# A change to a kernel

A Trainium2 kernel in raw Bass. Each change is traced through the code before it is run; then its result is given, and at the end why.

## The inputs

From the reference program:

~~~python
kernel_name = 'mk_decoder_preln_d2_seqx_r8_d2a8e2'
~~~

The reference program's inputs, by name, type and shape:

~~~text
x: float32 [16, 128, 128]
ctx_512: float32 [16, 120, 64]
L0_attn_W_in: float32 [128, 512]
L0_attn_W_delta: float32 [256, 256]
L0_attn_b_delta: float32 [256]
L0_attn_W_B: float32 [256, 16]
L0_attn_W_C: float32 [256, 16]
L0_attn_A_log: float32 [256, 16]
L0_attn_D_param: float32 [256]
L0_attn_W_out: float32 [256, 128]
L0_xattn_Wq: float32 [128, 128]
L0_xattn_bq: float32 [128]
L0_xattn_Wk: float32 [64, 128]
L0_xattn_bk: float32 [128]
L0_xattn_Wv: float32 [64, 128]
L0_xattn_bv: float32 [128]
L0_ffn_w_router: float32 [128, 8]
L0_ffn_w1: float32 [8, 128, 256]
L0_ffn_w3: float32 [8, 128, 256]
L0_ffn_w2: float32 [8, 256, 128]
L0_ffn_sw1: float32 [128, 256]
L0_ffn_sw3: float32 [128, 256]
L0_ffn_sw2: float32 [256, 128]
L1_attn_omega: float32 [1, 1, 256]
L1_attn_Win: float32 [512, 128]
L1_attn_Wl: float32 [256, 256]
L1_attn_bl: float32 [256]
L1_attn_Wv: float32 [256, 256]
L1_attn_bv: float32 [256]
L1_attn_Wout: float32 [128, 256]
L1_xattn_Wq: float32 [128, 128]
L1_xattn_bq: float32 [128]
L1_xattn_Wk: float32 [64, 128]
L1_xattn_bk: float32 [128]
L1_xattn_Wv: float32 [64, 128]
L1_xattn_bv: float32 [128]
L1_xattn_Wo: float32 [128, 128]
L1_xattn_bo: float32 [128]
L1_ffn_gate_wi: float32 [128, 512]
L1_ffn_gate_bi: float32 [512]
L1_ffn_gate_wo: float32 [512, 128]
L1_ffn_gate_bo: float32 [128]
L1_ffn_exp_wi: float32 [8, 128, 512]
L1_ffn_exp_bi: float32 [8, 512]
L1_ffn_exp_wo: float32 [8, 512, 128]
L1_ffn_exp_bo: float32 [8, 128]
~~~

## The kernel

This version passes the check below. Parts that the changes do not touch are left out, as marked.

~~~python
import numpy as np
import concourse.bass as bass
from concourse import mybir
from contextlib import ExitStack
F32 = mybir.dt.float32
BF16 = mybir.dt.bfloat16
ALU = mybir.AluOpType
ACT = mybir.ActivationFunctionType
AX = mybir.AxisListType
P = 128
B, T, D = 16, 128, 128
N = B * T
GB = 4
NG = B // GB
GT = GB * T
DI = 256
HI = DI // P
NS = 16
LK, DC = 120, 64
E = 8
H0 = 256
M0 = H0 // P
H1 = 512
M1 = H1 // P
NH, DK = 16, 8
HQ = 4
EPS = 1e-5
SELU_L = 1.0507009873554805
SELU_A = 1.6732632423543772
SELU_LA = SELU_L * SELU_A
NLN = 6
UR = 8
def decoder_program(nc, a, out):
    with ExitStack() as ctx:
        def sb(name, shape, dt=F32):
            return ctx.enter_context(nc.sbuf_tensor(name, shape, dt))
        def sem(name):
            return ctx.enter_context(nc.semaphore(name))
        ps = ctx.enter_context(nc.psum_tensor("ps", [P, 8, GT], F32))
        X = sb("X", [P, B, D])
        LN = sb("LN", [P, 2, N])
        xn = LN[:, 0, :].rearrange("p (b d) -> p b d", b=B)
        xnT = LN[:, 1, :]
        G = sb("G", [P, 6, HI, N])
        R = sb("R", [P, 4, 2, 2 * GT])
        stats = sb("stats", [P, B, 6])
        mv = sb("mv", [P, B, 2])
        rstd = sb("rstd", [P, B])
        mhalf = sb("mhalf", [P, B])
        ident = sb("ident", [P, P])
        ones = sb("ones", [P, P])
        sel = sb("sel", [3 * 32, 32, P], BF16)
        bc3 = sb("bc3", [3 * 32, N], BF16)
        hmask = sb("hmask", [P, HQ])
# ... lines 55 to 60 left out
        small = sb("small", [P, 4, B])
# ... lines 62 to 67 left out
        sdot = sb("sdot", [P, B])
        acc = sb("acc", [P, B])
# ... lines 70 to 81 left out
        ):
            w[name] = sb("w_" + name, shape)
        ew0 = sb("ew0", [P, 2, 3, M0 * P])
        ew1 = R[:, 0, :, :].rearrange("p s (w n) -> p s w n", w=2)
        S = {}
        for name in (
            "x_in", "w_mamba", "w_ctx", "w_lru", "w_att", "w_gate", "w_e0a", "w_e0b", "w_e1a", "w_e1b", "out_sent",
# ... lines 89 to 93 left out
            "rt_mm", "rt_sub", "rt_exp", "rt_cw", "up_mm", "silu0", "hid0", "down0", "res0",
            "xz_mm", "xz_ev", "l_mm", "l_ev", "v2_mm", "v2_ev", "lam_done", "z_silu", "sq_done", "vv_mm", "vv_read", "nb_done",
            "w_done", "dots_in", "vl_done", "r_dot", "r_s", "r_r", "r_acc", "r_g", "r_h", "r_lm", "g1_ready", "d_out", "d_res",
            "hq_mm", "hq_ev", "hk_mm", "hk_ev", "hv_mm", "hv_ev", "hs_mm", "hs_sub", "hs_exp", "ht_mm", "ht_ev", "ho_mm",
            "ho_norm", "hoT_mm", "hoT_ev", "hw_mm", "hw_res",
            "gu_mm", "g_act", "g_hid", "gl_mm", "gl_cw", "wt_mm", "wt_ev", "eb_mm", "eb_res",
            "up1_mm", "act1", "hid1", "down1", "res1", "coef_done", "coef_sp", "omega_ln",
        ):
            S[name] = sem(name)
        class Chain:
            def __init__(self, eng, s):
                self.eng, self.s, self.n = eng, s, 0
            def __call__(self, ins):
                self.n += 1
                ins.then_inc(self.s, 1)
                self.eng.wait_ge(self.s, self.n)
        block = ctx.enter_context(nc.Block())
        gcols = lambda g: slice(g * GT, (g + 1) * GT)
        gb = lambda g: slice(g * GB, (g + 1) * GB)
        GBUF = lambda i: G[:, i, :, :]
# ... lines 114 to 134 left out
        rvv = R[:, 3, :, :].rearrange("p s n -> p (s n)")
        col = lambda t, k: (t - k % 4) * (B // 4)
        sq = LN
        q1T = G[:, 0, 0, :]
        kb = G[:, 1:3, :, :].rearrange("p g h n -> p (g h n)")[:, 0:B * HQ * LK].rearrange(
            "p (b j k) -> p b j k", b=B, j=HQ)
        k1T = G[:, 0, 1, 0:B * LK].rearrange("p (b k) -> p b k", b=B)
        va = G[:, 3, :, :].rearrange("p h n -> p (h n)")[:, 0:B * NH * (DK + 1)].rearrange(
            "p (b h d) -> p b h d", b=B, h=NH)
        p1 = G[:, 4, 0, 0:NH * LK].rearrange("p (h k) -> p h k", h=NH)
        e1 = G[:, 4, 1, 0:NH * LK].rearrange("p (h k) -> p h k", h=NH)
        p1T = G[:, 5, 0, :].rearrange("p (h q) -> p h q", h=NH)
        o1 = G[:, 5, 1, 0:P]
        o1T = G[:, 5, 1, P:2 * P]
        o1r = G[:, 5, 1, 2 * P:2 * P + NH]
        def bank(i, n=1):
            return ps[:, i:i + n, :]
        @block.sync
        def _(sp):
            for g in range(NG):
                sp.dma_start(X[:, gb(g), :], a["x"].rearrange("b t d -> t b d")[:, gb(g), :]).then_inc(S["x_in"], 16)
            half = lambda ap: ap.rearrange("(k p) n -> p k n", p=P)
            row = lambda ap: ap.rearrange("(o n) -> o n", o=1)
            tiles = lambda ap: ap.rearrange("p (m n) -> p m n", n=P)
            def load(s, pairs):
                for name, src in pairs:
                    sp.dma_start(w[name][:], src).then_inc(S[s], 16)
            load("w_mamba", (("W_in", tiles(a["W_in"])), ("W_delta", half(a["W_delta"])), ("b_delta", a["b_delta"]),
                             ("W_BC", half(a["W_BC"])), ("A_log", half(a["A_log"])), ("D_param", a["D_param"]),
                             ("W_out", half(a["W_out"])), ("omega", a["omega"])))
            load("w_ctx", (("ctxT", a["ctxT"]), ("Wq0", a["Wq0"]), ("bq0", a["bq0"]), ("Wk0", a["Wk0"]),
                           ("Wv0", a["Wv0"]), ("router0", a["router0"])))
            load("w_lru", (("Win1", tiles(a["Win1"])), ("Wl", half(a["Wl"])), ("bl", a["bl"]),
                           ("Wv", half(a["Wv"])), ("bv", a["bv"]), ("Wout1", half(a["Wout1"]))))
            load("w_att", (("Wq1", a["Wq1"]), ("bq1", a["bq1"]), ("Wk1", a["Wk1"]), ("Wv1", a["Wv1"]),
                           ("Wo1", a["Wo1"]), ("bo1", row(a["bo1"]))))
            load("w_gate", (("gate_wi", tiles(a["gate_wi"])), ("gate_bi", a["gate_bi"]),
                            ("gate_wo", half(a["gate_wo"])), ("gate_bo", row(a["gate_bo"])),
                            ("exp_bi", a["exp_bi"]), ("exp_bo", a["exp_bo"])))
            def expert0(slot, s, w1, w3, w2):
                sp.dma_start(ew0[:, slot, 0, :], w1).then_inc(S[s], 16)
                sp.dma_start(ew0[:, slot, 1, :], w3).then_inc(S[s], 16)
                sp.dma_start(ew0[:, slot, 2, :].rearrange("p (m n) -> p m n", m=M0), half(w2)).then_inc(S[s], 16)
            expert0(0, "w_e0a", a["w1"][0], a["w3"][0], a["w2"][0])
            expert0(1, "w_e0b", a["w1"][1], a["w3"][1], a["w2"][1])
            for e in range(2, E + 1):
                sp.wait_ge(S["down0"], NG * (e - 1))
                if e < E:
                    expert0(e % 2, "w_e0b" if e % 2 else "w_e0a", a["w1"][e], a["w3"][e], a["w2"][e])
                else:
                    expert0(0, "w_e0a", a["sw1"], a["sw3"], a["sw2"])
            def expert1(slot, s, e):
                sp.dma_start(ew1[:, slot, 0, :], a["exp_wi"][e]).then_inc(S[s], 16)
                sp.dma_start(ew1[:, slot, 1, :].rearrange("p (m n) -> p m n", m=M1), half(a["exp_wo"][e])).then_inc(S[s], 16)
            sp.wait_ge(S["y_gated"], NG)
            for e in range(E):
                if e >= 2:
                    sp.wait_ge(S["down1"], NG * (e - 1))
                expert1(e % 2, "w_e1b" if e % 2 else "w_e1a", e)
            for g in range(NG):
                sp.wait_ge(S["res1"], NG * (E - 1) + g + 1)
                sp.dma_start(out.rearrange("b t d -> t b d")[:, gb(g), :], X[:, gb(g), :]).then_inc(S["out_sent"], 16)
            sp.wait_ge(S["out_sent"], 16 * NG)
        @block.gpsimd
        def _(pool):
            step = Chain(pool, S["pool_step"])
            gp = nc.gpsimd
            def rstd_of_ln(i):
                pool.wait_ge(S["ln_stats"], i + 1)
                gp.tensor_tensor(rstd[:], small[:, 0, :], mhalf[:], ALU.pow).then_inc(S["ln_rstd"], 1)
# ... lines 205 to 227 left out
            for g in range(NG):
                pool.wait_ge(S["dl_done"], 2 * g + 2)
                for n in range(NS):
                    i, j = g * NS + n, n % 2
                    pool.wait_ge(S["b_copied"], i + 1)
                    if i >= 2:
                        pool.wait_ge(S["scanned"], i - 1)
                    gp.tensor_tensor(
                        dBu[:, j, :].rearrange("p (h n) -> p h n", h=HI), duT[:, :, gcols(g)],
                        Bsb[:, j:j + 1, :].broadcast_to([P, HI, GT]), ALU.mult).then_inc(S["drive"], 1)
            step(gp.memset(nones[:], -1.0))
            for i in range(1, 4):
                rstd_of_ln(i)
            tok = lambda buf, g: buf[:, :, gcols(g)].rearrange("p h (b t) -> p h b t", b=GB)
            for g in range(NG):
                for buf, src, ready in ((vb, nb, "vv_read"), (vw, ww, "w_done")):
                    pool.wait_ge(S[ready], g + 1)
                    if buf is vb:
                        pool.wait_ge(S["nb_done"], g + 1)
                    gp.memset(tok(buf, g)[:, :, :, 0:1], 0.0)
                    gp.tensor_tensor(tok(buf, g)[:, :, :, 1:T], tok(vv, g)[:, :, :, 1:T], tok(src, g)[:, :, :, 0:T - 1],
                                     ALU.mult).then_inc(S["dots_in"], 1)
            at = lambda buf, t: buf.rearrange("p h (b t) -> p h b t", b=B)[:, :, :, bass.ds(t, 1)].rearrange("p h b o -> p h (b o)")
            def add_drive(t, k):
                pool.wait_ge(S["r_lm"], t)
                gp.tensor_tensor(grec[:, k % 2], lm[:, (k - 1) % 2, 0], at(nb, t), ALU.subtract).then_inc(S["r_g"], 1)
            with pool.Fori(0, T - 2 * UR + 1, UR) as t0:
                for k in range(1, UR + 1):
                    add_drive(t0 + k, k)
            for t in range(T - UR + 1, T):
                add_drive(t, t % UR)
            for i in range(4, NLN):
                rstd_of_ln(i)
        @block.scalar
        def _(act):
            sc = nc.scalar
            step = Chain(act, S["act_step"])
            def xnT_copy(i):
                for g in range(NG):
                    act.wait_ge(S["ln_tr"], i * NG + g + 1)
                    sc.copy(xnT[:, gcols(g)], bank(g)[:, 0, :]).then_inc(S["ln_xnT"], 1)
            act.wait_ge(S["w_mamba"], 16 * 8)
            step(sc.activation(negA[:].rearrange("p h n -> p (h n)"), w["A_log"][:].rearrange("p h n -> p (h n)"), ACT.Exp))
            step(sc.mul(negA[:].rearrange("p h n -> p (h n)"), negA[:].rearrange("p h n -> p (h n)"), -1.0))
            xnT_copy(0)
            for g in range(NG):
                for m in range(4):
                    act.wait_ge(S["in_mm"], 4 * g + m + 1)
                    dst = uT if m < HI else zT
                    sc.activation(dst[:, m % HI, gcols(g)], bank(4 + m)[:, 0, :], ACT.Silu).then_inc(S["in_silu"], 1)
            for g in range(NG):
                for m in range(HI):
                    act.wait_ge(S["dl_mm"], HI * g + m + 1)
                    sc.activation(tmpT[:, m, gcols(g)], bank(2 * (g % 2) + m)[:, 0, :], ACT.Abs,
                                  bias=w["b_delta"][:, m:m + 1]).then_inc(S["dl_abs"], 1)
            act.wait_ge(S["dl_abs"], HI * NG)
            step(sc.activation(tmpT[:], tmpT[:], ACT.Exp, scale=-1.0))
            sc.activation(tmpT[:], tmpT[:], ACT.Ln, bias=1.0).then_inc(S["dl_ln"], 1)
            def b_copy(i):
                act.wait_ge(S["b_bcast"], i + 1)
                if i >= 2:
                    act.wait_ge(S["drive"], i - 1)
                sc.copy(Bsb[:, i % 2, :], bank(4)[:, 0, :]).then_inc(S["b_copied"], 1)
# ... lines 291 to 320 left out
            for i in range((E + 1) * NG):
                for m in range(M0):
                    k = M0 * i + m
                    act.wait_ge(S["up_mm"], k + 1)
                    if i >= 2:
                        act.wait_ge(S["hid0"], k + 1 - 2 * M0)
                    sc.activation(sh[:, i % 2, m * GT:(m + 1) * GT], bank(m)[:, 0, :], ACT.Silu).then_inc(S["silu0"], 1)
            step(sc.activation(coef[:, 1, :], w["omega"][:], ACT.Abs))
            step(sc.activation(coef[:, 1, :], coef[:, 1, :], ACT.Exp, scale=-1.0))
            sc.activation(coef[:, 1, :], coef[:, 1, :], ACT.Ln, bias=1.0).then_inc(S["omega_ln"], 1)
            xnT_copy(3)
            act.wait_ge(S["coef_done"], 1)
            def xz_copy(g):
                for m in range(4):
                    act.wait_ge(S["xz_mm"], 4 * g + m + 1)
                    sc.copy((xi if m < HI else z1)[:, m % HI, gcols(g)], bank(4 + m)[:, 0, :]).then_inc(S["xz_ev"], 1)
            xz_copy(0)
            for g in range(NG):
# ... lines 339 to 347 left out
                        .then_inc(S["lam_done"], 1)
            for m in range(HI):
                sc.activation(z1[:, m, :], z1[:, m, :], ACT.Silu).then_inc(S["z_silu"], 1)
            xnT_copy(4)
            for g in range(NG):
                act.wait_ge(S["hq_mm"], g + 1)
                sc.activation(q1T[:, gcols(g)], bank(4 + g)[:, 0, :], ACT.Identity, bias=w["bq1"][:, 0:1]).then_inc(S["hq_ev"], 1)
            for g in range(NG):
                act.wait_ge(S["hv_mm"], g + 1)
                sc.copy(va[0:LK, gb(g), :, 0:DK],
                        bank(4 + g)[0:LK, 0, :].rearrange("p (b h d) -> p b h d", b=GB, h=NH)).then_inc(S["hv_ev"], 1)
            def head_out_copy(b):
                act.wait_ge(S["hoT_mm"], b + 1)
                if b >= 1:
                    act.wait_ge(S["hw_mm"], b)
                sc.copy(o1T, bank(7)[:, 0, 0:P]).then_inc(S["hoT_ev"], 1)
            for b in range(B):
                for q in range(2):
                    act.wait_ge(S["hs_sub"], 2 * b + q + 1)
                    if b >= 1:
                        act.wait_ge(S["ht_mm"], 2 * b - 1 + q)
                    sc.activation(e1[:, 8 * q:8 * q + 8, :], p1[:, 8 * q:8 * q + 8, :], ACT.Exp,
                                  scale=float(DK) ** -0.5).then_inc(S["hs_exp"], 1)
                for q in range(2):
                    act.wait_ge(S["ht_mm"], 2 * b + q + 1)
                    if b >= 1:
                        act.wait_ge(S["ho_mm"], b)
                    sc.copy(p1T[0:LK, 8 * q:8 * q + 8, :].rearrange("p (c h) q -> p c (h q)", c=2),
                            bank(4, 2)[0:LK, :, :]).then_inc(S["ht_ev"], 1)
                if b >= 1:
                    head_out_copy(b - 1)
            head_out_copy(B - 1)
            xnT_copy(5)
            def selu(i, slot, banks, lin_bias, exp_bias, mm_s, act_s):
                for m in range(M1):
                    act.wait_ge(S[mm_s], M1 * i + m + 1)
                    sc.activation(G[:, 0, slot, m * GT:(m + 1) * GT], banks[:, m, :], ACT.Exp, bias=exp_bias[m])
                    sc.activation(G[:, 1, slot, m * GT:(m + 1) * GT], banks[:, m, :], ACT.Relu, bias=lin_bias[m],
                                  scale=SELU_L).then_inc(S[act_s], 1)
            act.wait_ge(S["coef_sp"], 1)
            for g in range(NG):
# ... lines 389 to 400 left out
        def _(dve):
            v = nc.vector
            step = Chain(dve, S["dve_step"])
            def layer_norm(i):
                for b in range(B):
                    v.bn_stats(stats[:, b, :], X[:, b, :]) if b < B - 1 else step(v.bn_stats(stats[:, b, :], X[:, b, :]))
                for b in range(B):
                    v.bn_aggr(mv[:, b, :], stats[:, b, :]) if b < B - 1 else step(v.bn_aggr(mv[:, b, :], stats[:, b, :]))
                v.tensor_scalar(small[:, 0, :], mv[:, :, 1], EPS, None, ALU.add).then_inc(S["ln_stats"], 1)
                dve.wait_ge(S["ln_rstd"], i + 1)
                for b in range(B):
                    ins = v.tensor_scalar(xn[:, b, :], X[:, b, :], mv[:, b, 0:1], rstd[:, b:b + 1], ALU.subtract, ALU.mult)
                    if b % GB == GB - 1:
                        ins.then_inc(S["ln_xn"], 1)
# ... lines 415 to 506 left out
            def add_expert(i, cw, e, dn, rs):
                g = i % NG
                dve.wait_ge(S[dn], i + 1)
                for b in range(GB):
                    bi = g * GB + b
                    ins = v.scalar_tensor_tensor(X[:, bi, :], bank(4 + i % 2)[:, 0, b * D:(b + 1) * D], cw[:, bi, e:e + 1],
                                                 X[:, bi, :], ALU.mult, ALU.add)
                ins.then_inc(S[rs], 1)
# ... lines 515 to 533 left out
            def v_and_square(g):
                for m in range(HI):
                    dve.wait_ge(S["v2_mm"], HI * g + m + 1)
                    v.tensor_scalar(vv[:, m, gcols(g)], bank(2 - 2 * m)[:, 0, :], w["bv"][:, m:m + 1], None, ALU.add)\
                        .then_inc(S["v2_ev"], 1)
                dve.wait_ge(S["v2_ev"], HI * (g + 1))
                v.tensor_tensor(sq[:, :, gcols(g)], vv[:, :, gcols(g)], vv[:, :, gcols(g)], ALU.mult).then_inc(S["sq_done"], 1)
# ... lines 541 to 561 left out
            def to_next(t, k):
                src = lamvl.rearrange("p i h (b t) -> p i h b t", b=B)[:, :, :, :, bass.ds(t + 1, 1)]
                h = at(xi, t).unsqueeze(1).broadcast_to([P, 2, HI, B])
                return v.tensor_tensor(lm[:, k % 2], src.rearrange("p i h b o -> p i h (b o)"), h, ALU.mult)
            def advance(t, k, last=False):
                slot = lambda first: ps[:, first + k % 4, bass.ds(col(t, k), B)]
                dve.wait_ge(S["r_dot"], t)
                v.tensor_tensor(sdot[:], slot(0), acc[:], ALU.add).then_inc(S["r_s"], 1)
                dve.wait_ge(S["r_s"], t)
                v.tensor_tensor(rrec[:], at(ww, t), sdot[:].unsqueeze(1).broadcast_to([P, HI, B]), ALU.mult)\
                    .then_inc(S["r_r"], 1)
                if not last:
                    nxt = ps[:, 4 + (k + 1) % 4, bass.ds(col(t + 1, k + 1), B)]
                    v.tensor_tensor(acc[:], nxt, sdot[:], ALU.mult).then_inc(S["r_acc"], 1)
                dve.wait_ge(S["r_r"], t)
                dve.wait_ge(S["r_g"], t)
                v.tensor_tensor(at(xi, t), rrec[:], grec[:, k % 2], ALU.add).then_inc(S["r_h"], 1)
                if not last:
                    dve.wait_ge(S["r_h"], t)
                    to_next(t, k).then_inc(S["r_lm"], 1)
                    dve.wait_ge(S["r_acc"], t)
            dve.wait_ge(S["vl_done"], NG)
            step(v.memset(acc[:], 0.0))
# ... lines 585 to 592 left out
            for g in range(NG):
                v.tensor_tensor(nb[:, :, gcols(g)], xi[:, :, gcols(g)], z1[:, :, gcols(g)], ALU.mult).then_inc(S["g1_ready"], 1)
            for g in range(NG):
                dve.wait_ge(S["d_out"], g + 1)
                v.tensor_tensor(X[:, gb(g), :], X[:, gb(g), :], bank(g)[:, 0, :].rearrange("p (b d) -> p b d", b=GB),
                                ALU.add).then_inc(S["d_res"], 1)
            dve.wait_ge(S["d_res"], NG)
            layer_norm(4)
            for g in range(NG):
                dve.wait_ge(S["hk_mm"], g + 1)
                v.tensor_copy(k1T[:, gb(g), :], bank(g)[:, 0, 0:GB * LK].rearrange("p (b k) -> p b k", b=GB)).then_inc(S["hk_ev"], 1)
            dve.wait_ge(S["hk_ev"], NG)
            v.memset(va[0:LK, :, :, DK:DK + 1], 1.0).then_inc(S["hk_ev"], 1)
            for j in range(HQ):
                v.tensor_scalar(kb[:, :, j, :], k1T[:], hmask[:, j:j + 1], None, ALU.mult).then_inc(S["hk_ev"], 1)
            for b in range(B + 2):
                if b < B:
                    for q in range(2):
                        hh = slice(8 * q, 8 * q + 8)
                        dve.wait_ge(S["hs_mm"], 2 * b + q + 1)
                        sc2 = bank(2 * q, 2)[:, :, 0:HQ * LK].rearrange("p g (j k) -> p g j k", j=HQ)
                        step(v.tensor_reduce(small[:, 1, hh].rearrange("p (g j) -> p g j", j=HQ), sc2, AX.X, ALU.max))
                        if b >= 1:
                            dve.wait_ge(S["hs_exp"], 2 * b - 1 + q)
                        for r in range(2):
                            h4 = slice(8 * q + HQ * r, 8 * q + HQ * r + HQ)
                            ins = v.tensor_tensor(p1[:, h4, :], sc2[:, r],
                                                  small[:, 1, h4].unsqueeze(2).broadcast_to([P, HQ, LK]), ALU.subtract)
                        ins.then_inc(S["hs_sub"], 1)
                if 1 <= b <= B:
                    dve.wait_ge(S["ho_mm"], b)
                    po = bank(6)[:, 0, 0:NH * (DK + 1)].rearrange("p (h d) -> p h d", h=NH)
                    step(v.reciprocal(o1r, po[:, :, DK]))
                    if b >= 2:
                        dve.wait_ge(S["hoT_mm"], b - 1)
                    v.tensor_tensor(o1.rearrange("p (h d) -> p h d", h=NH), po[:, :, 0:DK],
                                    o1r.unsqueeze(2).broadcast_to([P, NH, DK]), ALU.mult).then_inc(S["ho_norm"], 1)
                if b >= 2:
                    c = b - 2
                    dve.wait_ge(S["hw_mm"], c + 1)
                    v.tensor_tensor(X[:, c, :], X[:, c, :], bank(7)[:, 0, P:2 * P], ALU.add).then_inc(S["hw_res"], 1)
            dve.wait_ge(S["hw_res"], B)
            layer_norm(5)
            dve.wait_ge(S["w_gate"], 16 * 6)
            v.tensor_scalar(ebs[:, 0, :], w["gate_bi"][:], SELU_L, None, ALU.mult)
            v.tensor_scalar(ebs[:, 1:, :], w["exp_bi"][:], SELU_L, None, ALU.mult).then_inc(S["coef_sp"], 1)
            def selu_sum(i, slot, a_s, h_s):
                dve.wait_ge(S[a_s], M1 * (i + 1))
                step(v.tensor_scalar(G[:, 0, slot, :], G[:, 0, slot, :], 1.0, 1.0, ALU.min, ALU.subtract))
                v.scalar_tensor_tensor(G[:, 2, slot, :], G[:, 0, slot, :], SELU_LA, G[:, 1, slot, :], ALU.mult,
                                       ALU.add).then_inc(S[h_s], 1)
            for g in range(NG):
                if g >= 2:
# ... lines 646 to 684 left out
        def _(pe):
            mm = nc.tensor.matmul
            def transpose_xn(i):
                for g in range(NG):
                    pe.wait_ge(S["ln_xn"], i * NG + g + 1)
                    for b in range(GB):
                        ins = nc.tensor.transpose(bank(g)[:, 0, b * T:(b + 1) * T], xn[:, g * GB + b, :], ident[:])
                    ins.then_inc(S["ln_tr"], 1)
            def down(i, ks, lhs, rhs, o, width=D):
                for b in range(GB):
                    for k in range(ks):
                        ins = mm(bank(o)[:, 0, b * width:(b + 1) * width], lhs(k, b), rhs(k), start=k == 0, stop=k == ks - 1)
                return ins
# ... lines 698 to 723 left out
            def broadcast(bank_i, r, g, s):
                mm(bank(bank_i)[:, 0, :], sel[:, r, :], bc3[:, gcols(g)],
                   start=True, stop=True).then_inc(S[s], 1)
            def b_ahead(n, g, i):
                pe.wait_ge(S["b_copied"], i + 2)
                broadcast(4, n, g, "b_bcast")
            def c_row(n, g, i):
                pe.wait_ge(S["hc"], i)
                broadcast(5, n + NS, g, "c_bcast")
            def y_sum(i, j, last=False):
                pe.wait_ge(S["hc"], i + 1)
                for m in range(HI):
                    ins = mm(bank(6 + m)[:, 0, :], ident[:], hC[:, j, m * GT:(m + 1) * GT], start=False, stop=last,
                             skip_group_check=True)
                ins.then_inc(S["y_acc"], 1)
# ... lines 739 to 820 left out
            def xz(g):
                pe.wait_ge(S["ln_xnT"], 3 * NG + g + 1)
                for m in range(4):
                    if g:
                        pe.wait_ge(S["xz_ev"], 4 * g - 3 + m)
                    mm(bank(4 + m)[:, 0, :], w["Win1"][:, m, :], xnT[:, gcols(g)], start=True, stop=True).then_inc(S["xz_mm"], 1)
            def lam_or_v(g, wt, banks, done, freed):
                for m in range(HI):
                    if freed[m][1] > 0:
                        pe.wait_ge(S[freed[m][0]], freed[m][1])
                    for k in range(HI):
                        ins = mm(bank(banks[m])[:, 0, :], wt[:, k, m * P:(m + 1) * P], xi[:, k, gcols(g)],
                                 start=k == 0, stop=k == HI - 1)
                    ins.then_inc(S[done], 1)
            def v_dot_v(g):
                pe.wait_ge(S["sq_done"], g + 1)
                if g:
                    pe.wait_ge(S["vv_read"], g)
                for k in range(HI):
                    ins = mm(bank(3)[:, 0, :], ones[:], sq[:, k, gcols(g)], start=k == 0, stop=k == HI - 1)
                ins.then_inc(S["vv_mm"], 1)
# ... lines 842 to 856 left out
            def dot(t, k):
                pe.wait_ge(S["r_lm"], t - 1)
                for h in range(HI):
                    ins = mm(ps[:, k % 4, bass.ds(col(t, k), B)], ones[:], lm[:, k % 2, 1, h, :], start=False, stop=h == HI - 1,
                             skip_group_check=True)
                ins.then_inc(S["r_dot"], 1)
# ... lines 863 to 867 left out
            for g in range(NG):
                pe.wait_ge(S["g1_ready"], g + 1)
                down(g, HI, lambda k, b: nb[:, k, (g * GB + b) * T:(g * GB + b + 1) * T], lambda k: w["Wout1"][:, k, :], g)\
                    .then_inc(S["d_out"], 1)
            transpose_xn(4)
            pe.wait_ge(S["w_att"], 16 * 6)
            for g in range(NG):
                pe.wait_ge(S["ln_xnT"], 4 * NG + g + 1)
                mm(bank(4 + g)[:, 0, :], w["Wq1"][:], xnT[:, gcols(g)], start=True, stop=True).then_inc(S["hq_mm"], 1)
            for g in range(NG):
                mm(bank(g)[:, 0, 0:GB * LK], w["Wk1"][:], w["ctxT"][:, gb(g), :].rearrange("p b k -> p (b k)"),
                   start=True, stop=True).then_inc(S["hk_mm"], 1)
            for g in range(NG):
                pe.wait_ge(S["hq_ev"], g + 1)
                for b in range(GB):
                    ins = mm(bank(4 + g)[0:LK, 0, b * D:(b + 1) * D], w["ctxT"][:, g * GB + b, :], w["Wv1"][:], start=True, stop=True)
                ins.then_inc(S["hv_mm"], 1)
            def head_scores(b, q):
                for r in range(2 * q, 2 * q + 2):
                    rows = slice(32 * r, 32 * r + 32)
                    ins = mm(bank(r)[:, 0, 0:HQ * LK], q1T[rows, b * T:(b + 1) * T],
                             kb[rows, b, :, :].rearrange("p j k -> p (j k)"), start=True, stop=True)
                ins.then_inc(S["hs_mm"], 1)
            def head_out_transpose(b):
                pe.wait_ge(S["ho_norm"], b + 1)
                if b:
                    pe.wait_ge(S["hw_res"], b)
                nc.tensor.transpose(bank(7)[:, 0, 0:P], o1, ident[:]).then_inc(S["hoT_mm"], 1)
            def head_out(b):
                pe.wait_ge(S["hoT_ev"], b + 1)
                mm(bank(7)[:, 0, P:2 * P], o1T, w["Wo1"][:], start=True, stop=False)
                mm(bank(7)[:, 0, P:2 * P], ones[0:1, :], w["bo1"][:], start=False, stop=True).then_inc(S["hw_mm"], 1)
            pe.wait_ge(S["hk_ev"], NG + 1 + HQ)
            head_scores(0, 0)
            head_scores(0, 1)
            for b in range(B):
                if b == 0:
                    pe.wait_ge(S["hv_ev"], NG)
                for q in range(2):
                    if b < B - 1:
                        pe.wait_ge(S["hs_sub"], 2 * b + q + 1)
                        head_scores(b + 1, q)
                    pe.wait_ge(S["hs_exp"], 2 * b + q + 1)
                    if 2 * b + q:
                        pe.wait_ge(S["ht_ev"], 2 * b + q)
                    for h in range(8):
                        ins = nc.tensor.transpose(bank(4 + h // 4)[0:LK, 0, (h % 4) * T:(h % 4 + 1) * T], e1[:, 8 * q + h, :], ident[:])
                    ins.then_inc(S["ht_mm"], 1)
                if b:
                    head_out_transpose(b - 1)
                pe.wait_ge(S["ht_ev"], 2 * b + 2)
                for h in range(NH):
                    ins = mm(bank(6)[:, 0, h * (DK + 1):(h + 1) * (DK + 1)], p1T[0:LK, h, :], va[0:LK, b, h, :], start=True, stop=True)
                ins.then_inc(S["ho_mm"], 1)
                if b:
                    head_out(b - 1)
            head_out_transpose(B - 1)
            head_out(B - 1)
            transpose_xn(5)
            pe.wait_ge(S["w_gate"], 16 * 6)
            def logits(g):
                pe.wait_ge(S["g_hid"], g + 1)
                for b in range(GB):
                    o = bank(4 + g)[:, 0, b * D:(b + 1) * D]
                    for m in range(M1):
                        mm(o, G[:, 2, g % 2, m * GT + b * T:m * GT + (b + 1) * T], w["gate_wo"][:, m, :], start=m == 0, stop=False)
                    ins = mm(o, ones[0:1, :], w["gate_bo"][:], start=False, stop=True)
                ins.then_inc(S["gl_mm"], 1)
            for g in range(NG):
                pe.wait_ge(S["ln_xnT"], 5 * NG + (g + 1 if g else NG))
                for m in range(M1):
                    if g:
                        pe.wait_ge(S["g_act"], M1 * (g - 1) + m + 1)
                    mm(bank(m)[:, 0, :], w["gate_wi"][:, m, :], xnT[:, gcols(g)], start=True, stop=True).then_inc(S["gu_mm"], 1)
                if g:
                    logits(g - 1)
# ... lines 944 to 977 left out
def kernel(**inputs):
# ... lines 979 to 982 left out
    I = {k: _np.asarray(v) for k, v in inputs.items()}
# ... lines 984 to 1008 left out
    for name, v in lay.items():
        v = _np.ascontiguousarray(v)
        arrays[f"in_{name}_dram"] = v
        args[name] = nc.dram_tensor(f"in_{name}_dram", v.shape, _mybir.dt.from_np(v.dtype), kind="ExternalInput").ap()
    res = nc.dram_tensor("out_0_dram", (B, T, D), F32, kind="ExternalOutput").ap()
# ... lines 1014 to 1017 left out
~~~

## The check

Each version is built for the chip and then run in the instruction-level simulator with its race detector on. The run must end, and the outputs must be finite and agree with the reference within bounds. A version can fail by a data race, a semaphore race, a deadlock, NaN or inf, wrong values, a read of memory that it has not written, or a refusal by the build. The simulator fills memory that was never written with NaN and refuses most reads of bytes that still belong to an earlier tile.

## Change 1, to the kernel above

~~~diff
--- before.py
+++ after.py
@@ -4,6 +4,7 @@
 from contextlib import ExitStack
 F32 = mybir.dt.float32
 BF16 = mybir.dt.bfloat16
+F32R = mybir.dt.float32r
 ALU = mybir.AluOpType
 ACT = mybir.ActivationFunctionType
 AX = mybir.AxisListType
@@ -41,7 +42,6 @@
         LN = sb("LN", [P, 2, N])
         xn = LN[:, 0, :].rearrange("p (b d) -> p b d", b=B)
         xnT = LN[:, 1, :]
-        G = sb("G", [P, 6, HI, N])
         R = sb("R", [P, 4, 2, 2 * GT])
         stats = sb("stats", [P, B, 6])
         mv = sb("mv", [P, B, 2])
@@ -82,6 +82,11 @@
         ):
             w[name] = sb("w_" + name, shape)
         ew0 = sb("ew0", [P, 2, 3, M0 * P])
+        with nc.sbuf_tensor("G", [P, 6, HI, N], F32) as G:
+            pass
+        qhl = sb("qhl", [P, HI, N], F32R)
+        sb("over_G1_to_G4", [P, 4, HI, N])
+        kz = sb("kz", [P, 2, 2, HQ * LK], F32R)
         ew1 = R[:, 0, :, :].rearrange("p s (w n) -> p s w n", w=2)
         S = {}
         for name in (
@@ -94,8 +99,8 @@
             "rt_mm", "rt_sub", "rt_exp", "rt_cw", "up_mm", "silu0", "hid0", "down0", "res0",
             "xz_mm", "xz_ev", "l_mm", "l_ev", "v2_mm", "v2_ev", "lam_done", "z_silu", "sq_done", "vv_mm", "vv_read", "nb_done",
             "w_done", "dots_in", "vl_done", "r_dot", "r_s", "r_r", "r_acc", "r_g", "r_h", "r_lm", "g1_ready", "d_out", "d_res",
-            "hq_mm", "hq_ev", "hk_mm", "hk_ev", "hv_mm", "hv_ev", "hs_mm", "hs_sub", "hs_exp", "ht_mm", "ht_ev", "ho_mm",
-            "ho_norm", "hoT_mm", "hoT_ev", "hw_mm", "hw_res",
+            "hq_mm", "hq_ev", "hq_lo", "hk_mm", "hk_ev", "hk_split", "hv_mm", "hv_ev", "bo_mm", "bo_ev", "bo_add", "kz_ready", "vz_ready",
+            "hs_mm", "hs_sub", "hs_exp", "hs_inv", "hs_norm", "ht_mm", "ht_ev", "ho_mm", "ho_ev", "hw_mm", "hw_res",
             "gu_mm", "g_act", "g_hid", "gl_mm", "gl_cw", "wt_mm", "wt_ev", "eb_mm", "eb_res",
             "up1_mm", "act1", "hid1", "down1", "res1", "coef_done", "coef_sp", "omega_ln",
         ):
@@ -135,18 +140,16 @@
         rvv = R[:, 3, :, :].rearrange("p s n -> p (s n)")
         col = lambda t, k: (t - k % 4) * (B // 4)
         sq = LN
-        q1T = G[:, 0, 0, :]
-        kb = G[:, 1:3, :, :].rearrange("p g h n -> p (g h n)")[:, 0:B * HQ * LK].rearrange(
-            "p (b j k) -> p b j k", b=B, j=HQ)
-        k1T = G[:, 0, 1, 0:B * LK].rearrange("p (b k) -> p b k", b=B)
-        va = G[:, 3, :, :].rearrange("p h n -> p (h n)")[:, 0:B * NH * (DK + 1)].rearrange(
-            "p (b h d) -> p b h d", b=B, h=NH)
-        p1 = G[:, 4, 0, 0:NH * LK].rearrange("p (h k) -> p h k", h=NH)
-        e1 = G[:, 4, 1, 0:NH * LK].rearrange("p (h k) -> p h k", h=NH)
-        p1T = G[:, 5, 0, :].rearrange("p (h q) -> p h q", h=NH)
-        o1 = G[:, 5, 1, 0:P]
-        o1T = G[:, 5, 1, P:2 * P]
-        o1r = G[:, 5, 1, 2 * P:2 * P + NH]
+        k1T = R[:, 1, :, :].rearrange("p s n -> p (s n)")[:, 0:B * LK].rearrange("p (b k) -> p b k", b=B)
+        khl = R[:, 2:4, :, :].rearrange("p i s n -> p i (s n)")[:, :, 0:B * LK].rearrange("p i (b k) -> p i b k", b=B)
+        v1S = G[:, 1, 0, :].rearrange("p (b d) -> p b d", b=B)
+        p1 = G[:, 2, 0, 0:NH * LK].rearrange("p (h k) -> p h k", h=NH)
+        e1 = G[:, 2, 1, 0:NH * LK].rearrange("p (h k) -> p h k", h=NH)
+        n1 = G[:, 3, 0, 0:NH * LK].rearrange("p (h k) -> p h k", h=NH)
+        n1T = G[:, 3, 1, :].rearrange("p (h q) -> p h q", h=NH)
+        vz = G[:, 4, 0, 0:2 * HQ * P].rearrange("p (s j c) -> p s j c", s=2, j=HQ)
+        oT = G[:, 4, 1, 0:P]
+        bo_b = G[:, 4, 1, P:2 * P]
         def bank(i, n=1):
             return ps[:, i:i + n, :]
         @block.sync
@@ -256,8 +259,42 @@
                     add_drive(t0 + k, k)
             for t in range(T - UR + 1, T):
                 add_drive(t, t % UR)
-            for i in range(4, NLN):
-                rstd_of_ln(i)
+            pool.wait_ge(S["hk_ev"], NG)
+            step(gp.tensor_copy(khl[:, 0].bitcast(F32R), k1T))
+            gp.tensor_tensor(khl[:, 1].bitcast(F32R), k1T, khl[:, 0], ALU.subtract).then_inc(S["hk_split"], 1)
+            pool.wait_ge(S["d_out"], NG)
+            step(gp.memset(vz, 0.0))
+            rstd_of_ln(4)
+            def keys(b):
+                if b >= 2:
+                    pool.wait_ge(S["hs_mm"], 2 * (b - 1))
+                for i in range(2):
+                    ins = gp.tensor_tensor(kz[:, b % 2, i, :].rearrange("p (j k) -> p j k", j=HQ),
+                                           khl[:, i, b, :].unsqueeze(1).broadcast_to([P, HQ, LK]),
+                                           hmask[:].unsqueeze(2).broadcast_to([P, HQ, LK]), ALU.mult)
+                ins.then_inc(S["kz_ready"], 1)
+            pool.wait_ge(S["hk_split"], 1)
+            keys(0)
+            pool.wait_ge(S["bo_ev"], 1)
+            pool.wait_ge(S["ln_xn"], 5 * NG)
+            gp.tensor_tensor(X[:], X[:], bo_b.unsqueeze(1).broadcast_to([P, B, D]), ALU.add).then_inc(S["bo_add"], 1)
+            for b in range(B):
+                if b + 1 < B:
+                    keys(b + 1)
+                if b >= 2:
+                    pool.wait_ge(S["ho_mm"], b - 1)
+                for j in range(HQ):
+                    ins = gp.tensor_copy(vz[0:LK, b % 2, j].rearrange("p (r i d) -> p r i d", r=4, i=HQ)[:, :, j, :],
+                                         v1S[0:LK, b, :].rearrange("p (r i d) -> p r i d", r=4, i=HQ)[:, :, j, :])
+                ins.then_inc(S["vz_ready"], 1)
+                for q in range(2):
+                    hh = slice(8 * q, 8 * q + 8)
+                    pool.wait_ge(S["hs_inv"], 2 * b + q + 1)
+                    if b:
+                        pool.wait_ge(S["ht_mm"], 2 * b - 1 + q)
+                    gp.tensor_tensor(n1[:, hh, :], e1[:, hh, :], small[:, 3, hh].unsqueeze(2).broadcast_to([P, 8, LK]), ALU.mult)\
+                        .then_inc(S["hs_norm"], 1)
+            rstd_of_ln(5)
         @block.scalar
         def _(act):
             sc = nc.scalar
@@ -348,34 +385,44 @@
                         .then_inc(S["lam_done"], 1)
             for m in range(HI):
                 sc.activation(z1[:, m, :], z1[:, m, :], ACT.Silu).then_inc(S["z_silu"], 1)
+            for g in range(NG):
+                act.wait_ge(S["hk_mm"], g + 1)
+                sc.copy(k1T[:, gb(g), :], bank(4 + g)[:, 0, 0:GB * LK].rearrange("p (b k) -> p b k", b=GB)).then_inc(S["hk_ev"], 1)
+            for g in range(NG):
+                act.wait_ge(S["hv_mm"], g + 1)
+                act.wait_ge(S["g1_ready"], NG)
+                sc.copy(v1S[0:LK, gb(g), :], bank(4 + g)[0:LK, 0, :].rearrange("p (b d) -> p b d", b=GB)).then_inc(S["hv_ev"], 1)
+            act.wait_ge(S["bo_mm"], 1)
+            sc.copy(bo_b, bank(4)[:, 0, 0:P]).then_inc(S["bo_ev"], 1)
             xnT_copy(4)
             for g in range(NG):
                 act.wait_ge(S["hq_mm"], g + 1)
-                sc.activation(q1T[:, gcols(g)], bank(4 + g)[:, 0, :], ACT.Identity, bias=w["bq1"][:, 0:1]).then_inc(S["hq_ev"], 1)
-            for g in range(NG):
-                act.wait_ge(S["hv_mm"], g + 1)
-                sc.copy(va[0:LK, gb(g), :, 0:DK],
-                        bank(4 + g)[0:LK, 0, :].rearrange("p (b h d) -> p b h d", b=GB, h=NH)).then_inc(S["hv_ev"], 1)
+                sc.activation(qhl[:, 0, gcols(g)], bank(4 + g)[:, 0, :], ACT.Identity, bias=w["bq1"][:, 0:1]).then_inc(S["hq_ev"], 1)
             def head_out_copy(b):
-                act.wait_ge(S["hoT_mm"], b + 1)
-                if b >= 1:
+                act.wait_ge(S["ho_mm"], b + 1)
+                if b:
                     act.wait_ge(S["hw_mm"], b)
-                sc.copy(o1T, bank(7)[:, 0, 0:P]).then_inc(S["hoT_ev"], 1)
-            for b in range(B):
+                for r in range(4):
+                    rows = slice(32 * r, 32 * r + 32)
+                    ins = sc.copy(oT[rows, :], bank(6)[rows, 0, r * T:(r + 1) * T])
+                ins.then_inc(S["ho_ev"], 1)
+            for b in range(-1, B):
                 for q in range(2):
-                    act.wait_ge(S["hs_sub"], 2 * b + q + 1)
-                    if b >= 1:
-                        act.wait_ge(S["ht_mm"], 2 * b - 1 + q)
-                    sc.activation(e1[:, 8 * q:8 * q + 8, :], p1[:, 8 * q:8 * q + 8, :], ACT.Exp,
-                                  scale=float(DK) ** -0.5).then_inc(S["hs_exp"], 1)
-                for q in range(2):
-                    act.wait_ge(S["ht_mm"], 2 * b + q + 1)
-                    if b >= 1:
-                        act.wait_ge(S["ho_mm"], b)
-                    sc.copy(p1T[0:LK, 8 * q:8 * q + 8, :].rearrange("p (c h) q -> p c (h q)", c=2),
-                            bank(4, 2)[0:LK, :, :]).then_inc(S["ht_ev"], 1)
-                if b >= 1:
-                    head_out_copy(b - 1)
+                    if b >= 0:
+                        act.wait_ge(S["ht_mm"], 2 * b + q + 1)
+                        if b:
+                            act.wait_ge(S["ho_mm"], b)
+                        sc.copy(n1T[0:LK, 8 * q:8 * q + 8, :].rearrange("p (c h) q -> p c (h q)", c=2),
+                                bank(4, 2)[0:LK, :, :]).then_inc(S["ht_ev"], 1)
+                    if b + 1 < B:
+                        c = b + 1
+                        act.wait_ge(S["hs_sub"], 2 * c + q + 1)
+                        if c:
+                            act.wait_ge(S["hs_norm"], 2 * c - 1 + q)
+                        sc.activation(e1[:, 8 * q:8 * q + 8, :], p1[:, 8 * q:8 * q + 8, :], ACT.Exp,
+                                      scale=float(DK) ** -0.5).then_inc(S["hs_exp"], 1)
+                    if q == 0 and b >= 1:
+                        head_out_copy(b - 1)
             head_out_copy(B - 1)
             xnT_copy(5)
             def selu(i, slot, banks, lin_bias, exp_bias, mm_s, act_s):
@@ -570,13 +617,12 @@
                 dve.wait_ge(S["r_s"], t)
                 v.tensor_tensor(rrec[:], at(ww, t), sdot[:].unsqueeze(1).broadcast_to([P, HI, B]), ALU.mult)\
                     .then_inc(S["r_r"], 1)
-                if not last:
-                    nxt = ps[:, 4 + (k + 1) % 4, bass.ds(col(t + 1, k + 1), B)]
-                    v.tensor_tensor(acc[:], nxt, sdot[:], ALU.mult).then_inc(S["r_acc"], 1)
                 dve.wait_ge(S["r_r"], t)
                 dve.wait_ge(S["r_g"], t)
                 v.tensor_tensor(at(xi, t), rrec[:], grec[:, k % 2], ALU.add).then_inc(S["r_h"], 1)
                 if not last:
+                    nxt = ps[:, 4 + (k + 1) % 4, bass.ds(col(t + 1, k + 1), B)]
+                    v.tensor_tensor(acc[:], nxt, sdot[:], ALU.mult).then_inc(S["r_acc"], 1)
                     dve.wait_ge(S["r_h"], t)
                     to_next(t, k).then_inc(S["r_lm"], 1)
                     dve.wait_ge(S["r_acc"], t)
@@ -599,38 +645,40 @@
             dve.wait_ge(S["d_res"], NG)
             layer_norm(4)
             for g in range(NG):
-                dve.wait_ge(S["hk_mm"], g + 1)
-                v.tensor_copy(k1T[:, gb(g), :], bank(g)[:, 0, 0:GB * LK].rearrange("p (b k) -> p b k", b=GB)).then_inc(S["hk_ev"], 1)
-            dve.wait_ge(S["hk_ev"], NG)
-            v.memset(va[0:LK, :, :, DK:DK + 1], 1.0).then_inc(S["hk_ev"], 1)
-            for j in range(HQ):
-                v.tensor_scalar(kb[:, :, j, :], k1T[:], hmask[:, j:j + 1], None, ALU.mult).then_inc(S["hk_ev"], 1)
+                dve.wait_ge(S["hq_ev"], g + 1)
+                v.scalar_tensor_tensor(qhl[:, 1, gcols(g)], bank(4 + g)[:, 0, :], w["bq1"][:, 0:1], qhl[:, 0, gcols(g)].bitcast(F32),
+                                       ALU.add, ALU.subtract).then_inc(S["hq_lo"], 1)
+            def head_sums(b, q):
+                hh = slice(8 * q, 8 * q + 8)
+                dve.wait_ge(S["hs_exp"], 2 * b + q + 1)
+                step(v.tensor_reduce(small[:, 2, hh], e1[:, hh, :], AX.X, ALU.add))
+                if b:
+                    dve.wait_ge(S["hs_norm"], 2 * b - 1 + q)
+                v.reciprocal(small[:, 3, hh], small[:, 2, hh]).then_inc(S["hs_inv"], 1)
             for b in range(B + 2):
-                if b < B:
-                    for q in range(2):
+                for q in range(2):
+                    if b < B:
                         hh = slice(8 * q, 8 * q + 8)
                         dve.wait_ge(S["hs_mm"], 2 * b + q + 1)
                         sc2 = bank(2 * q, 2)[:, :, 0:HQ * LK].rearrange("p g (j k) -> p g j k", j=HQ)
                         step(v.tensor_reduce(small[:, 1, hh].rearrange("p (g j) -> p g j", j=HQ), sc2, AX.X, ALU.max))
-                        if b >= 1:
+                        if b:
                             dve.wait_ge(S["hs_exp"], 2 * b - 1 + q)
                         for r in range(2):
                             h4 = slice(8 * q + HQ * r, 8 * q + HQ * r + HQ)
                             ins = v.tensor_tensor(p1[:, h4, :], sc2[:, r],
                                                   small[:, 1, h4].unsqueeze(2).broadcast_to([P, HQ, LK]), ALU.subtract)
                         ins.then_inc(S["hs_sub"], 1)
-                if 1 <= b <= B:
-                    dve.wait_ge(S["ho_mm"], b)
-                    po = bank(6)[:, 0, 0:NH * (DK + 1)].rearrange("p (h d) -> p h d", h=NH)
-                    step(v.reciprocal(o1r, po[:, :, DK]))
-                    if b >= 2:
-                        dve.wait_ge(S["hoT_mm"], b - 1)
-                    v.tensor_tensor(o1.rearrange("p (h d) -> p h d", h=NH), po[:, :, 0:DK],
-                                    o1r.unsqueeze(2).broadcast_to([P, NH, DK]), ALU.mult).then_inc(S["ho_norm"], 1)
+                    if q == 0 and 1 <= b <= B:
+                        head_sums(b - 1, 1)
+                    if q and b < B:
+                        head_sums(b, 0)
                 if b >= 2:
                     c = b - 2
                     dve.wait_ge(S["hw_mm"], c + 1)
-                    v.tensor_tensor(X[:, c, :], X[:, c, :], bank(7)[:, 0, P:2 * P], ALU.add).then_inc(S["hw_res"], 1)
+                    if c == 0:
+                        dve.wait_ge(S["bo_add"], 1)
+                    v.tensor_tensor(X[:, c, :], X[:, c, :], bank(7)[:, 0, 0:P], ALU.add).then_inc(S["hw_res"], 1)
             dve.wait_ge(S["hw_res"], B)
             layer_norm(5)
             dve.wait_ge(S["w_gate"], 16 * 6)
@@ -869,59 +917,62 @@
                 pe.wait_ge(S["g1_ready"], g + 1)
                 down(g, HI, lambda k, b: nb[:, k, (g * GB + b) * T:(g * GB + b + 1) * T], lambda k: w["Wout1"][:, k, :], g)\
                     .then_inc(S["d_out"], 1)
+            pe.wait_ge(S["w_att"], 16 * 6)
+            for g in range(NG):
+                mm(bank(4 + g)[:, 0, 0:GB * LK], w["Wk1"][:], w["ctxT"][:, gb(g), :].rearrange("p b k -> p (b k)"),
+                   start=True, stop=True).then_inc(S["hk_mm"], 1)
+            for g in range(NG):
+                pe.wait_ge(S["hk_ev"], g + 1)
+                for b in range(GB):
+                    ins = mm(bank(4 + g)[0:LK, 0, b * D:(b + 1) * D], w["ctxT"][:, g * GB + b, :], w["Wv1"][:], start=True, stop=True)
+                ins.then_inc(S["hv_mm"], 1)
+            pe.wait_ge(S["hv_ev"], 1)
+            mm(bank(4)[:, 0, 0:P], ones[0:1, :], w["bo1"][:], start=True, stop=True).then_inc(S["bo_mm"], 1)
+            pe.wait_ge(S["hv_ev"], NG)
+            pe.wait_ge(S["bo_ev"], 1)
             transpose_xn(4)
-            pe.wait_ge(S["w_att"], 16 * 6)
             for g in range(NG):
                 pe.wait_ge(S["ln_xnT"], 4 * NG + g + 1)
                 mm(bank(4 + g)[:, 0, :], w["Wq1"][:], xnT[:, gcols(g)], start=True, stop=True).then_inc(S["hq_mm"], 1)
-            for g in range(NG):
-                mm(bank(g)[:, 0, 0:GB * LK], w["Wk1"][:], w["ctxT"][:, gb(g), :].rearrange("p b k -> p (b k)"),
-                   start=True, stop=True).then_inc(S["hk_mm"], 1)
-            for g in range(NG):
-                pe.wait_ge(S["hq_ev"], g + 1)
-                for b in range(GB):
-                    ins = mm(bank(4 + g)[0:LK, 0, b * D:(b + 1) * D], w["ctxT"][:, g * GB + b, :], w["Wv1"][:], start=True, stop=True)
-                ins.then_inc(S["hv_mm"], 1)
             def head_scores(b, q):
+                pe.wait_ge(S["kz_ready"], b + 1)
                 for r in range(2 * q, 2 * q + 2):
                     rows = slice(32 * r, 32 * r + 32)
-                    ins = mm(bank(r)[:, 0, 0:HQ * LK], q1T[rows, b * T:(b + 1) * T],
-                             kb[rows, b, :, :].rearrange("p j k -> p (j k)"), start=True, stop=True)
+                    for n, (i, j) in enumerate(((0, 0), (0, 1), (1, 0))):
+                        ins = mm(bank(r)[:, 0, 0:HQ * LK], qhl[rows, i, b * T:(b + 1) * T], kz[rows, b % 2, j, :],
+                                 start=n == 0, stop=n == 2)
                 ins.then_inc(S["hs_mm"], 1)
-            def head_out_transpose(b):
-                pe.wait_ge(S["ho_norm"], b + 1)
+            def head_values(b):
+                pe.wait_ge(S["ht_ev"], 2 * b + 2)
+                pe.wait_ge(S["vz_ready"], b + 1)
+                if b:
+                    pe.wait_ge(S["ho_ev"], b)
+                for j in range(HQ):
+                    ins = mm(bank(6)[:, 0, :].rearrange("p (r q) -> p r q", r=4), vz[0:LK, b % 2, j, :],
+                             n1T[0:LK].rearrange("p (r j) q -> p j r q", j=HQ)[:, j], start=j == 0, stop=j == HQ - 1)
+                ins.then_inc(S["ho_mm"], 1)
+            def head_out(b):
+                pe.wait_ge(S["ho_ev"], b + 1)
                 if b:
                     pe.wait_ge(S["hw_res"], b)
-                nc.tensor.transpose(bank(7)[:, 0, 0:P], o1, ident[:]).then_inc(S["hoT_mm"], 1)
-            def head_out(b):
-                pe.wait_ge(S["hoT_ev"], b + 1)
-                mm(bank(7)[:, 0, P:2 * P], o1T, w["Wo1"][:], start=True, stop=False)
-                mm(bank(7)[:, 0, P:2 * P], ones[0:1, :], w["bo1"][:], start=False, stop=True).then_inc(S["hw_mm"], 1)
-            pe.wait_ge(S["hk_ev"], NG + 1 + HQ)
+                mm(bank(7)[:, 0, 0:P], oT, w["Wo1"][:], start=True, stop=True).then_inc(S["hw_mm"], 1)
+            pe.wait_ge(S["hq_lo"], NG)
             head_scores(0, 0)
             head_scores(0, 1)
             for b in range(B):
-                if b == 0:
-                    pe.wait_ge(S["hv_ev"], NG)
                 for q in range(2):
                     if b < B - 1:
                         pe.wait_ge(S["hs_sub"], 2 * b + q + 1)
                         head_scores(b + 1, q)
-                    pe.wait_ge(S["hs_exp"], 2 * b + q + 1)
+                    if b:
+                        head_out(b - 1) if q else head_values(b - 1)
+                    pe.wait_ge(S["hs_norm"], 2 * b + q + 1)
                     if 2 * b + q:
                         pe.wait_ge(S["ht_ev"], 2 * b + q)
                     for h in range(8):
-                        ins = nc.tensor.transpose(bank(4 + h // 4)[0:LK, 0, (h % 4) * T:(h % 4 + 1) * T], e1[:, 8 * q + h, :], ident[:])
+                        ins = nc.tensor.transpose(bank(4 + h // 4)[0:LK, 0, (h % 4) * T:(h % 4 + 1) * T], n1[:, 8 * q + h, :], ident[:])
                     ins.then_inc(S["ht_mm"], 1)
-                if b:
-                    head_out_transpose(b - 1)
-                pe.wait_ge(S["ht_ev"], 2 * b + 2)
-                for h in range(NH):
-                    ins = mm(bank(6)[:, 0, h * (DK + 1):(h + 1) * (DK + 1)], p1T[0:LK, h, :], va[0:LK, b, h, :], start=True, stop=True)
-                ins.then_inc(S["ho_mm"], 1)
-                if b:
-                    head_out(b - 1)
-            head_out_transpose(B - 1)
+            head_values(B - 1)
             head_out(B - 1)
             transpose_xn(5)
             pe.wait_ge(S["w_gate"], 16 * 6)
~~~

### Trace

1. Hunks.
- `F32R` defined.
- `G` leaves its early place; it is allocated after `ew0` in a `with ... pass` and freed at once; `qhl` (F32R), `over_G1_to_G4`, `kz` (F32R) follow.
- Semaphores: `hq_lo`, `hk_split`, `bo_*`, `kz_ready`, `vz_ready`, `hs_inv`, `hs_norm`, `ho_ev` added; `ho_norm`, `hoT_*` dropped.
- Views: `k1T` in R[1], `khl` in R[2:4], `v1S` G1, `p1`/`e1` G2, `n1`/`n1T` G3, `vz`/`oT`/`bo_b` G4.
- Pool: key split, `vz` memset, `keys`, bias add on X, `vz` copies, `n1`.
- ACT: k, v, bias copies before `xnT_copy(4)`; `qhl[:,0]`; new head loop.
- DVE `advance`: the `acc` product moves later.
- DVE: `qhl[:,1]`, `head_sums`, residual from bank 7 columns 0:P.
- PE: K, V, bias matmuls into banks 4-7 before `transpose_xn(4)`; three-term scores; `head_values` in bank 6.

2. Layout. G is 6·2·2048·4 = 98304 bytes per partition. `qhl` takes 16384, the filler 65536, `kz` 2·2·480·4 = 7680; the sum 89600 lies inside G's range. If freed bytes are handed out again in order, `qhl` overlays G0 and `kz` the start of G5. No printed attention view of G uses G0 or G5. G0 is next written by `selu`, after `xnT_copy(5)`, which follows `hw_res` 16 and so every score matmul. How the builder treats a freed tensor still in use is not printed, and the Trainium skill does not say.

3. Can K matmuls overwrite banks 4-7 while `advance` reads `nxt` there? They follow `down`, whose last group waits `g1_ready` 4, incremented by DVE ops placed after the recurrence. ACT copies after `hk_mm` g+1; V matmuls wait `hk_ev` g+1; the bias matmul into bank 4 waits `hv_ev` 1; Q matmuls follow `hv_ev` 4 and `bo_ev` 1. Every reuse of these banks is gated.

4. `k1T` overwrites R[1], `khl` R[2:4], where `rvv` is R[3]. The writes follow `hk_mm`, hence `g1_ready` 4. The definitions of `lm` and `grec` (lines 62 to 67) and the views of `nb` and `xi` (lines 114 to 134) are left out. `act.wait_ge(S["g1_ready"], NG)` guards `v1S`, and pool's `d_out` 4 guards the `vz` memset. If `nb` lay in G1, `v1S` would still be safe: `hv_mm` follows `d_out` matmuls, and the Trainium skill, "TensorE: Matmul & The Clock Gate", states that matmuls start and end in program order.

5. Does pool block `rstd_of_ln(4)`? It first waits `hk_ev` 4, which needs only `hk_mm`, which needs `g1_ready` and `w_att`. No dependence on layer norm 4, so no cycle. PE's `hv_ev` 4 and `bo_ev` come from ACT before `xnT_copy(4)`; both are reachable.

6. Pool split. `step` orders the copy to `khl[:,0]` before the subtract; `pool.wait_ge(S["hk_split"], 1)` precedes `keys(0)`. All operands are SBUF. `khl` is written through an F32R bitcast and read as F32; the bytes are four wide either way, and matmul operands `qhl`, `kz` are written under their own F32R names. `kz` slot b%2: b=2 waits `hs_mm` 2, both halves of batch 0; b=15 waits 28, batch 13 done. PE waits `kz_ready` b+1. Sound.

7. Bias add on X: after `ln_xn` 20, the last normalise of LN 4. DVE's first residual waits `bo_add` 1; later ones follow that wait on the same queue. `bo_b` is awaited by `bo_ev` 1.

8. `qhl[:,1]`: DVE reads bank 4+g after `hq_ev` g+1, while ACT moves to bank 5+g; different banks. One PSUM tensor input only. PE waits `hq_lo` 4 before scores, and so before transposes reuse banks 4, 5 and before banks 6, 7 are rewritten.

9. Scores: each row tile r writes its own bank r, three matmuls with `start` on the first. Rewrite for b+1 waits `hs_sub` 2b+q+1. High·high + high·low + low·high gives the fp32 product to within the dropped low·low term.

10. Who writes `v1S` before pool reads it in the `vz` copies? ACT, incrementing `hv_ev`. Pool has no `hv_ev` wait. It does wait `bo_ev` 1; that copy waits `bo_mm`, which waits `hv_ev` 1, covering group 0 by that chain. For groups 1-3: pool waits `hs_inv` 1 in trip b=0, which derives from `hs_exp`, `hs_sub`, `hs_mm`, and PE passed `pe.wait_ge(S["hv_ev"], NG)` before those. Batch 0 is in group 0, so the first copy is covered by `bo_ev`, the rest by `hs_inv`. The memset is closed by `step`. Slot reuse: b=2 waits `ho_mm` 1, batch 0's read.

11. Softmax counts. `hs_sub`, `hs_exp`, `hs_inv`, `hs_norm`, `ht_mm`, `ht_ev` each rise in order (0,0),(0,1),(1,0)..., so (b,q) gives 2b+q+1. `e1` rewrite for (c,q) waits `hs_norm` 2c-1+q, which is (c-1,q); that follows `hs_inv`, hence DVE's reduce read. `small[:,2]` rewrite at (b,q): waits `hs_exp` (b,q), which followed `hs_norm` (b-1,q), hence the reciprocal. `small[:,3]` waits `hs_norm` (b-1,q). `n1` waits `ht_mm` (b-1,q). `p1` waits `hs_exp` (b-1,q). `n1T` waits `ho_mm` b.

12. Deadlock run. DVE: sub(0,0), sub(0,1), sums(0,0), sub(1,0), sums(0,1). ACT: exp(0,0), exp(0,1), copy(0,0), exp(1,0). PE b=0,q=0: scores(1,0) need `kz_ready` 2, made at pool b=0 start; then `hs_norm` 1, from sums(0,0). q=1: scores(1,1), `hs_norm` 2 needs sums(0,1), after sub(1,0), which needs `hs_mm` 3 and `hs_exp` 1: met. PE b=1,q=0: scores(2,0) need `hs_sub` 3 and `kz_ready` 3; `keys(2)` runs after norm(0,1), waiting `hs_mm` 2: met. `head_values(0)` needs `ht_ev` 2: copy(0,1) follows exp(1,0), needing `hs_sub` 3, `hs_norm` 1: met. Then `hs_norm` 3 needs sums(1,0), after sub(1,1) and exp(1,0): met. q=1: `head_out(0)` needs `ho_ev` 1; ACT b=1,q=0 does copy(1,0), exp(2,0) waiting `hs_sub` 5, then the copy. sub(2,0) needs `hs_mm` 5 (issued) and follows no residual in DVE trips 0-1. DVE b=2 ends on `hw_mm` 1, reachable. `head_out(1)` needs exp(3,0), sub(3,0), after residual 0: chain advances. Tail: `head_values(15)` needs `ho_ev` 15, from ACT b=15,q=0; met.

13. Values. Head h = 4r+j owns channels 32r+8j+d. `vz[j]` keeps channel group j in each quadrant, zeros elsewhere. Column block r, term j uses head 4r+j; row 32r+8j+d receives that head's output. ACT takes rows 32r of block r: correct `oT`. Moving size 4·128 = 512, one bank. Bank 6 rewrite waits `ho_ev` b, `oT` waits `hw_mm` b, bank 7 waits `hw_res` b.

14. `advance`: the `acc` write still follows `r_s` t, which completed the read of `acc`; `r_acc` t closes it before the next `sdot`. Counts unchanged.

15. Weighing. No unordered access, cycle or value error was found. The riskiest access is pool's read of `v1S`, closed for batch 0 by `bo_ev` through `pe.wait_ge(S["hv_ev"], 1)` and later by `pe.wait_ge(S["hv_ev"], NG)`. Residual risk lies in the overlay of freed `G`, F32R operand rules and left-out views. The forecast is a pass.

Verdict before the run: it passes the check (chance of passing: 62 in 100).

### Result

The version passed the check.

## Why change 1 passed

A near version read memory that it had not written, or went out of bounds:

~~~text
RuntimeError: Attempt to read data for sbuf tensor G (id: 65) accessed memory that's potentially conflicting with
  - qhl (line 37, 
~~~

From that version to this one:

~~~diff
--- before.py
+++ after.py
@@ -647,5 +647,5 @@
             for g in range(NG):
                 dve.wait_ge(S["hq_ev"], g + 1)
-                v.scalar_tensor_tensor(qhl[:, 1, gcols(g)], bank(4 + g)[:, 0, :], w["bq1"][:, 0:1], G[:, 0, 0, gcols(g)],
+                v.scalar_tensor_tensor(qhl[:, 1, gcols(g)], bank(4 + g)[:, 0, :], w["bq1"][:, 0:1], qhl[:, 0, gcols(g)].bitcast(F32),
                                        ALU.add, ALU.subtract).then_inc(S["hq_lo"], 1)
             def head_sums(b, q):
~~~

The weak place is the overlay. `G` is freed at once, and `qhl` (2·2048·4 = 16384 bytes per partition) takes the bytes of `G[:, 0]`. ACT writes the high part under the name `qhl`: `sc.activation(qhl[:, 0, gcols(g)], bank(4 + g)[:, 0, :], ACT.Identity, ...)`. DVE reads it back to form the low part.

The near version read it as `G[:, 0, 0, gcols(g)]`, likely the same bytes under the older name. The run stopped on a read of `G` "potentially conflicting with" `qhl`. The message names the tensors, not the instruction; the two versions differ only in this operand.

The deciding rule comes from the check and the message, not from a skill page: for most reads, bytes last written under one tensor's name must be read under that name. `qhl[:, 0, gcols(g)].bitcast(F32)` keeps the name and changes only the dtype. `dve.wait_ge(S["hq_ev"], g + 1)` orders the read in both versions, so the near fault was one of naming, likely harmless on a chip (not run).

The other printed attention views of `G` lie in G1 to G4, under `over_G1_to_G4`, which no printed line writes; `k1T` and `khl` lie in `R`. `kz` is written and read as `kz`. The original kernel kept `G` live, with no such overlay printed. The pass settles nothing about F32R matmuls on the chip.

The trace in hindsight. Step 2 came closest: "No printed attention view of G uses G0 or G5", with the sum 16384 + 65536 + 7680 = 89600 inside 98304. It only assumed the overlay and left the handling of a freed tensor open. Step 8 checked banks and waits for the `qhl[:, 1]` op but never the name of its SBUF input, the operand that decides the case. Step 4 rested on left-out views. The near message confirms that `qhl` overlaps `G`. The pass settles, for the build and simulator only, the use of freed `G`, the F32R operands and the left-out views.

To carry over. When a freed SBUF tensor is overlaid by a new one to obtain another dtype, check every read of the shared bytes: the simulator refuses most reads that do not use the name that last wrote them, so use that name, with `bitcast` for the dtype, even where a semaphore already orders it.
